# A change to a kernel

A Trainium2 kernel in raw Bass for eight cores. Each change is traced through the code before it is run; then its result is given, and at the end why.

## The inputs

From the reference program:

~~~python
kernel_name = 'mk_seq_preln_d1_jaxref_1024_b41d9e'
def setup_inputs(seed: int = 0):
    np.random.seed(seed)
    _w = jnp.asarray
    def _L0_attn_setup():
        import jax, jax.numpy as jnp
        import numpy as np
        BLOCK = 1024
        def _block_cumsum_flat(x):
            shape = x.shape
            flat = x.reshape(-1, BLOCK)
            y = jnp.cumsum(flat, axis=-1)
            return y.reshape(shape)
        key = jax.random.key(seed)
        k1, k2, k3 = jax.random.split(key, 3)
        b, s, h = (8, 4096, 1024)
        x = jax.random.normal(k1, (b, s, h), dtype=jnp.float32)
        bound = 1.0 / np.sqrt(h)
        W = jax.random.uniform(k2, (h, h), dtype=jnp.float32, minval=-bound, maxval=bound)
        bias = jax.random.uniform(k3, (h,), dtype=jnp.float32, minval=-bound, maxval=bound)
        return {'x': x, 'W': W, 'bias': bias}
    _L0_attn_in = _L0_attn_setup()
    def _L0_ffn_setup():
        import jax, jax.numpy as jnp
        import numpy as np
        D_IN, D_HID = (1024, 4096)
        def _ternary(key, shape):
            return jax.random.randint(key, shape, -1, 2).astype(jnp.float32)
        def _tlin(x, w, s):
            return jnp.einsum('bsi,oi->bso', x, w) * s
        key = jax.random.key(seed)
        ks = jax.random.split(key, 12)
        inv = lambda fan: 1.0 / np.sqrt(fan).astype(np.float32)
        return {'x': jax.random.normal(ks[0], (4, 2048, D_IN), dtype=jnp.float32), 'w1_w': _ternary(ks[1], (D_HID, D_IN)), 'w1_s': jax.random.uniform(ks[2], (D_HID,), dtype=jnp.float32) * inv(D_IN), 'w2_w': _ternary(ks[3], (D_HID, D_IN)), 'w2_s': jax.random.uniform(ks[4], (D_HID,), dtype=jnp.float32) * inv(D_IN), 'h1_w': _ternary(ks[5], (D_HID, D_HID)), 'h1_s': jax.random.uniform(ks[6], (D_HID,), dtype=jnp.float32) * inv(D_HID), 'h2_w': _ternary(ks[7], (D_HID, D_HID)), 'h2_s': jax.random.uniform(ks[8], (D_HID,), dtype=jnp.float32) * inv(D_HID), 'w3_w': _ternary(ks[9], (D_IN, D_HID)), 'w3_s': jax.random.uniform(ks[10], (D_IN,), dtype=jnp.float32) * inv(D_HID)}
    _L0_ffn_in = _L0_ffn_setup()
    _d = {
        "L0_attn_x": _L0_attn_in["x"],
        "L0_attn_W": _L0_attn_in["W"],
        "L0_attn_bias": _L0_attn_in["bias"],
        "L0_ffn_w1_w": _L0_ffn_in["w1_w"],
        "L0_ffn_w1_s": _L0_ffn_in["w1_s"],
        "L0_ffn_w2_w": _L0_ffn_in["w2_w"],
        "L0_ffn_w2_s": _L0_ffn_in["w2_s"],
        "L0_ffn_h1_w": _L0_ffn_in["h1_w"],
        "L0_ffn_h1_s": _L0_ffn_in["h1_s"],
        "L0_ffn_h2_w": _L0_ffn_in["h2_w"],
        "L0_ffn_h2_s": _L0_ffn_in["h2_s"],
        "L0_ffn_w3_w": _L0_ffn_in["w3_w"],
        "L0_ffn_w3_s": _L0_ffn_in["w3_s"],
    }
    _x0 = _d["L0_attn_x"]
    _d["L0_attn_x"] = jax.random.normal(jax.random.fold_in(jax.random.key(seed), 1), (8, 2048, 1024), dtype=_x0.dtype)
    del _x0
    return _d
~~~

## The kernel

This version passes the check below. Parts that the changes do not touch are left out, as marked.

~~~python
import numpy as np
import ml_dtypes
import concourse.bass as bass
import concourse.mybir as mybir
from contextlib import ExitStack
from concourse.bass_utils import run_bass_kernel_spmd
BF16NP = ml_dtypes.bfloat16
F32 = mybir.dt.float32
BF16 = mybir.dt.bfloat16
AF = mybir.ActivationFunctionType
ALU = mybir.AluOpType
ADD, SUB, MUL = ALU.add, ALU.subtract, ALU.mult
P = 128
C = 1024
HT = 512
NCH = 2
TPC = NCH * C
ND = 8
INV_D = 1.0 / 1024.0
# ... lines 20 to 31 left out
def opener(n, p):
    return (OPENS_FIRST if first(n) else OPENS)[p]
# ... lines 34 to 56 left out
for _c, _first in ((0, dict(B11=1, B21=8, B22=3, B12=2, T1=2, T3=0, T2=5, T4=6, X=4, XT=7)),
                   (1, dict(B11=1, B21=2, B22=3, B12=8, T1=8, T3=4, T2=7, T4=6, X=5, XT=0))):
    PLACES[_c, "h1"] = dict(_first, free=(_first["X"], _first["XT"]))
    for _l, _n in (("h1", "h2"), ("h2", "w3")):
# ... lines 61 to 68 stand in the diff
T_NO = {}
for _t in (1, 2, 3, 4):
    _n = 0
    for _c in range(NCH):
        for _l in range(3):
            for _k in ((8, 16) if _t == 4 else [p[1] for p in H1_PARTS[_c].values()] if _l == 0 else H23_PARTS[_t]):
                _n += 1
                T_NO[_t, _c, _l, _k] = _n
# ... lines 77 to 94 stand in the diff
        return nc.dram_tensor(name, shape, dt, kind="ExternalInput").ap()
    xT = din("xT", [1024, TPC])
    wT = din("wT", [1024, 1024])
# ... lines 98 to 106 left out
    biasr = din("biasr", [1, 1024])
    ones_d = din("ones", [P, P], BF16)
    outT = nc.dram_tensor("outT", [1024, TPC], F32, kind="ExternalOutput").ap()
    x1d = nc.dram_tensor("x1d", [1024, TPC], F32, kind="Internal").ap()
# ... lines 111 to 120 stand in the diff
            return ec(nc.semaphore(name))
        sl = [sb("sl%d" % i, 8192, BF16) for i in range(9)]
# ... lines 123 to 129 stand in the diff
        sh1_sb = sb("sh1_sb", 32, F32)
# ... lines 131 to 141 stand in the diff
        s_st12 = [sem("s_st12_%d" % i) for i in range(2)]
        s_st22 = [sem("s_st22_%d" % i) for i in range(2)]
        s_b12 = [sem("s_b12_%d" % i) for i in range(2)]
        s_b22 = [sem("s_b22_%d" % i) for i in range(2)]
# ... lines 146 to 154 stand in the diff
        v_uD = sem("v_uD")
# ... lines 156 to 165 stand in the diff
        def x_t(c, i):
            return f32(sl[2 * c + i // 4], 4096 * (i % 4), C)
        def w_raw(i):
            return f32(sl[4 + i // 4], 4096 * (i % 4), C)
        def w_cum(i):
            return sl[6][:, i * C:(i + 1) * C]
        def xbf(c, i):
            return sl[7 + c][:, i * C:(i + 1) * C]
# ... lines 174 to 195 stand in the diff
        def blk(q, b):
            return raw[q % 2][:, b * 2048:(b + 1) * 2048]
        def ssum(k):
            return sums[:, {1: 0, 2: 1, 4: 2}[k] * 2048: {1: 0, 2: 1, 4: 2}[k] * 2048 + 2048]
# ... lines 200 to 203 left out
        def x_blk(c, i, h, k0=0, k1=4):
            t = sl[PLACES[c, "h1"]["X"]]
# ... lines 206 to 233 left out
        def stage12(k):
            return tmp[:, 256 * (k % 2): 256 * (k % 2) + 256].bitcast(BF16)
        def stage22(k):
            return tmp[:, 512 + 256 * (k % 2): 512 + 256 * (k % 2) + 256].bitcast(BF16)
        q_h, s1_h, u2_h = tmp[:, 1024:1536], tmp[:, 3072:3584], tmp[:, 3584:4096]
        x11, x12, x21, x22 = (tmp[:, 512 * j: 512 * j + 512] for j in range(4))
        s1a, s1b, u2_o, q_o = (tmp[:, 2048 + 512 * j: 2560 + 512 * j] for j in range(4))
        def bank(key):
            return ps[CHAIN_AT[key] % 4]
        def bank_of(n, p):
            return bank(("P", n, opener(n, p)))
# ... lines 245 to 256 stand in the diff
            if p == 5:
                return v_c12, n + 1
# ... lines 259 to 280 stand in the diff
            def spill(n, k):
                c, i = divmod(n, NU)
                j = (i - 16) % 16
                m = hidden_upto(n)
                if j < 15:
                    e.wait_ge(a_c22, m)
                    e.dma_start(out=sp22[:, j * HT:(j + 1) * HT], in_=stage22(k)).then_inc(s_st22[k % 2], 16)
                    e.wait_ge(a_c12, m + 2 * pairs_upto(n))
                    e.dma_start(out=sp12[:, j * HT:(j + 1) * HT], in_=stage12(k)).then_inc(s_st12[k % 2], 16)
                    return
                nxt = NEXT[layer_of(i)]
                done = 15 * (m // 16)
                for t in range(2):
                    e.wait_ge(s_st12[t], 16 * ((done + 1 - t) // 2))
                e.wait_ge(s_pe, PE_AT["P", n, 1])
                for t, (k0, k1) in enumerate(SPILL_PARTS):
                    e.dma_start(out=opnd(c, nxt, "B12", k0, k1), in_=sp12[:, k0 * HT:k1 * HT]).then_inc(s_b12[t], 16)
                for t in range(2):
                    e.wait_ge(s_st22[t], 16 * ((done + 1 - t) // 2))
                e.wait_ge(s_pe, PE_AT["P", n, 6])
                for t, (k0, k1) in enumerate(SPILL_PARTS):
                    e.dma_start(out=opnd(c, nxt, "B22", k0, k1), in_=sp22[:, k0 * HT:k1 * HT]).then_inc(s_b22[t], 16)
            k = 0
            for c in range(NCH):
# ... lines 305 to 316 left out
                for j in range(4):
# ... lines 318 to 332 left out
                    if j == 0 and c == 0:
                        e.wait_ge(s_xnst, 16)
                        e.wait_ge(s_pe, PE_AT["P", NU - 5, 4])
                        e.dma_start(out=sl[PLACES[1, "h1"]["X"]][:, :], in_=xnd).then_inc(s_xnld, 16)
# ... lines 337 to 345 left out
        def _(e):
            def load(q, b):
                c, g = divmod(q, NQ)
                src, r = (w12, g) if g < 8 else (h1w, g - 8) if g < 24 else (h2w, g - 24) if g < 40 else (w3w, g - 40)
                r = 4 * r + b
                e.dma_start(out=blk(q, b), in_=src[r * P:(r + 1) * P, :]).then_inc(s_w[q % 2][b], 16)
            def refill(q):
                if q + 2 >= NCH * NQ:
# ... lines 354 to 356 left out
                load(q + 2, 2)
                load(q + 2, 0)
                e.wait_ge(s_pe, PE_AT["P", n, 3])
# ... lines 360 to 377 stand in the diff
                    if n == 0:
                        e.wait_ge(s_x1[0], 128)
                        e.wait_ge(s_x1[1], 128)
                    e.wait_ge(v_c22, doubled(n))
                    e.wait_ge(a_c12, hidden_upto(n) + 2 * pairs_upto(n))
                    for h, name in enumerate(("B12", "B22")):
                        e.tensor_tensor(opnd(c, "h1", name, p), half(gate1, h), half(c22_big, h), MUL).then_inc(g_u1, 1)
                    e.wait_ge(v_c21, doubled(n))
                    for h, name in enumerate(("B11", "B21")):
                        e.tensor_tensor(opnd(c, "h1", name, p), half(gate0, h), half(c21_big, h), MUL).then_inc(g_u0, 1)
# ... lines 388 to 391 left out
        @block.tensor
        def _(e):
# ... lines 394 to 424 stand in the diff
                m.then_inc(s_pe, 1)
            def weights_ready(n, p):
# ... lines 427 to 431 left out
            def chain_ready(n, p):
                if p == opener(n, p):
# ... lines 434 to 446 left out
            def first_layer(c, pr):
                n = NU * c + pr
                q = group_of(n)
                for p in ORDER:
                    weights_ready(n, p)
                    chain_ready(n, p)
                    if pr == 0 and p in (1, 2, 3):
                        if c == 0:
                            e.wait_ge(v_xn, ND)
# ... lines 456 to 465 left out
            def operand_ready(n, p, k):
# ... lines 467 to 471 left out
                elif l == 0:
                    if k in (0, 15):
                        if p in (1, 2, 3):
                            e.wait_ge(g_u1 if p == 3 else g_u0, 2 * (16 * c + max(k + 1, 15)))
# ... lines 476 to 495 left out
            def unit(n):
                c, i = divmod(n, NU)
                q = group_of(n)
                for p in order_of(n):
                    weights_ready(n, p)
                    chain_ready(n, p)
                    for k in range(16):
                        if first(n):
                            operand_ready(n, p, k)
                        opens = p == opener(n, p) or (first(n) and p in SECOND_BANK)
                        m = e.matmul(one_bank(n, p), lhs(q, p)[:, k * P:(k + 1) * P],
# ... lines 507 to 566 stand in the diff
                if k == 1:
                    if q:
# ... lines 569 to 572 left out
                elif k == 2:
# ... lines 574 to 577 left out
                    e.tensor_tensor(ssum(2), ssum(1), blk(q, 0), SUB).then_inc(v_S[2], 1)
                elif k == 3:
                    e.wait_ge(v_S[1], q + 1)
                    e.wait_ge(w[0], 16 * (q // 2 + 1))
                    e.tensor_tensor(blk(q, 2), blk(q, 0), blk(q, 2), SUB).then_inc(v_S[3], 1)
                else:
# ... lines 584 to 587 left out
                    e.tensor_tensor(ssum(4), blk(q, 1), ssum(2), SUB).then_inc(v_S[4], 1)
            def x_sums(c):
                if c == 0:
                    e.wait_ge(v_xn, 8)
                else:
                    e.wait_ge(s_xnld, 16)
                e.tensor_tensor(x_sum3(c, 3), x_blk(c, 1, 1), x_blk(c, 0, 1), SUB).then_inc(v_X[3], 1)
                e.wait_ge(v_X[3], c + 1)
                e.tensor_tensor(x_sum3(c, 2), x_sum3(c, 3), x_blk(c, 0, 0), ADD).then_inc(v_X[2], 1)
                e.tensor_tensor(x_blk(c, 0, 1), x_blk(c, 0, 1), x_blk(c, 0, 0), SUB).then_inc(v_X[1], 1)
                e.wait_ge(v_X[2], c + 1)
                e.tensor_tensor(x_sum3(c, 4), x_blk(c, 1, 0), x_sum3(c, 2), SUB).then_inc(v_X[4], 1)
            def t3(c, layer, k0, k1):
                e.tensor_tensor(opnd(c, layer, "T3", k0, k1), opnd(c, layer, "B22", k0, k1),
                                opnd(c, layer, "B12", k0, k1), SUB).then_inc(v_T[3], 1)
# ... lines 603 to 606 left out
            def t1(c, layer, k0, k1):
                e.tensor_tensor(opnd(c, layer, "T1", k0, k1), opnd(c, layer, "B12", k0, k1),
                                opnd(c, layer, "B11", k0, k1), SUB).then_inc(v_T[1], 1)
            def t4(c, l):
                layer = ("h1", "h2", "w3")[l]
                for k0, k1 in ((0, 8), (8, 16)):
                    e.tensor_tensor(opnd(c, layer, "T4", k0, k1), opnd(c, layer, "B21", k0, k1),
                                    opnd(c, layer, "T2", k0, k1), SUB).then_inc(v_T[4], 1)
            def scale2(pr, h):
                return s2_sb[:, 2 * pr + h: 2 * pr + h + 1]
            def first_layer(c, pr):
# ... lines 618 to 628 left out
                for h in range(2):
                    e.scalar_tensor_tensor(half(q_big(c), h), half(D, h), scale2(pr, h), half(s1s_big(c), h),
                                           MUL, ADD).then_inc(v_q, 1)
# ... lines 632 to 638 left out
                if n:
                    e.wait_ge(g_u1, 2 * pairs_upto(n - 1))
# ... lines 641 to 643 left out
                for h in range(2):
                    e.scalar_tensor_tensor(half(c22_big, h), half(B, h), scale2(pr, h), half(q_big(c), h),
                                           MUL, ADD).then_inc(v_c22, 1)
# ... lines 647 to 650 left out
                if n:
                    e.wait_ge(g_u0, 2 * pairs_upto(n - 1))
                for h in range(2):
                    e.scalar_tensor_tensor(half(c21_big, h), half(B, h), scale2(pr, h), half(s1s_big(c), h),
                                           MUL, ADD).then_inc(v_c21, 1)
                if pr == 15:
                    weight_sum(group_of(n) + 1, 4)
                    weight_sum(group_of(n) + 1, 3)
                if pr in H1_PARTS[c]:
                    hidden_sums(c, *H1_PARTS[c][pr])
                if pr == 15:
                    hidden_sums(c, *H1_PARTS[c][16])
            def hidden_sums(c, k0, k1):
                e.wait_ge(g_u1, 2 * (16 * c + k1))
# ... lines 665 to 671 stand in the diff
            def hidden(n):
                c, i = divmod(n, NU)
# ... lines 674 to 750 left out
            def outputs(n):
# ... lines 752 to 782 left out
                e.scalar_tensor_tensor(x22, B, sb_, x22, MUL, ADD).then_inc(v_c22, 1)
                e.wait_ge(s_pe, PE_AT["P", n, 3])
                e.wait_ge(v_r12, outs_upto(n))
                e.scalar_tensor_tensor(x12, D, sa, x12, MUL, ADD).then_inc(v_c12, 1)
                e.wait_ge(s_pe, PE_AT["P", n, 4])
                e.wait_ge(v_r21, outs_upto(n))
                e.scalar_tensor_tensor(x21, B, sb_, x21, MUL, ADD).then_inc(v_c21, 1)
                if c == 0 and j == 1:
                    x_sums(1)
            def outputs_first(n):
# ... lines 793 to 800 left out
                e.scalar_tensor_tensor(u2_o, B, sa, s1a, MUL, ADD).then_inc(v_u2, 1)
                e.wait_ge(s_rx[1], w)
                e.scalar_tensor_tensor(x12, D, sa, x12, MUL, ADD).then_inc(v_uD, 1)
# ... lines 804 to 807 left out
                e.scalar_tensor_tensor(x11, A, sa, x11, MUL, ADD).then_inc(e_c11, 1)
# ... lines 809 to 813 left out
                e.scalar_tensor_tensor(x12, D2, sa, x12, MUL, ADD).then_inc(v_c12, 1)
                e.wait_ge(s_rx[3], w)
                e.scalar_tensor_tensor(x22, D2, sb_, x22, MUL, ADD).then_inc(v_r22, 1)
                e.wait_ge(s_pe, PE_AT["P", n, 7])
                e.scalar_tensor_tensor(q_o, B, sb_, s1b, MUL, ADD).then_inc(v_q, 1)
# ... lines 819 to 823 left out
                weight_sum(q + 1, 1)
                weight_sum(q + 1, 2)
# ... lines 826 to 834 stand in the diff
            e.tensor_tensor_scan(bsum, ones_row[0:1, :], brow, 0.0, MUL, ADD).then_inc(v_bsum, 1)
            for i in range(ND):
# ... lines 837 to 886 stand in the diff
                    if i in (16, 32):
                        hidden_first(n)
# ... lines 889 to 893 left out
                        outputs(n)
        @block.scalar
# ... lines 896 to 917 stand in the diff
                e.wait_ge(s_pe, PE_AT["P", n, 1])
                if n:
                    e.wait_ge(v_u2, n)
                    e.wait_ge(v_c21, doubled(n - 1))
                e.activation(s1_big(c), A[:, :], AF.Copy).then_inc(a_s1, 1)
                for h in range(2):
                    e.activation(half(s1s_big(c), h), half(A, h), AF.Copy,
                                 scale=s2_sb[:, 2 * pr + h: 2 * pr + h + 1]).then_inc(a_s1s, 1)
# ... lines 926 to 933 stand in the diff
                e.wait_ge(v_c12, n + 1)
                if n:
                    e.wait_ge(g_u1, 2 * pairs_upto(n - 1))
                for h in range(2):
                    e.activation(half(gate1, h), half(u2_big(c), h), AF.Silu,
                                 scale=s1_sb[:, 2 * pr + h: 2 * pr + h + 1]).then_inc(a_c12, 1)
            def hidden(n, k):
# ... lines 941 to 945 left out
                lo, hi = sh[:, j:j + 1], sh[:, 16 + j:17 + j]
# ... lines 947 to 949 left out
                e.activation(s1_h, A, AF.Copy).then_inc(a_s1, 1)
                e.wait_ge(s_pe, PE_AT["P", n, 2])
                e.activation(opnd(c, nxt, "B11", j), A, AF.Gelu, scale=lo).then_inc(e_c11, 1)
                e.wait_ge(v_c22, doubled(n))
                if i == 16:
                    e.wait_ge(g_u0, 32 * (c + 1))
                if j < 15 and k >= 2:
                    e.wait_ge(s_st22[k % 2], 16 * (k // 2))
                e.activation(stage22(k) if j < 15 else opnd(c, nxt, "B22", 15), q_h, AF.Gelu, scale=hi).then_inc(a_c22, 1)
# ... lines 959 to 961 left out
                e.activation(stage12(k) if j < 15 else opnd(c, nxt, "B12", 15), u2_h, AF.Gelu, scale=lo).then_inc(a_c12, 1)
                e.wait_ge(v_c21, doubled(n))
                e.activation(opnd(c, nxt, "B21", j), s1_h, AF.Gelu, scale=hi).then_inc(a_c21, 1)
            def outputs(n):
                j = n % NU - 48
                A = one_bank(n, 1)
                e.wait_ge(s_pe, PE_AT["P", n, 1])
                e.wait_ge(v_c21, doubled(n - 1))
# ... lines 970 to 1005 stand in the diff
                for i in range(48, NU):
                    outputs(NU * c + i)
    return nc
_NC_CACHE = None
def kernel(L0_attn_x, L0_attn_W, L0_attn_bias,
# ... lines 1011 to 1028 left out
    shared = dict(wT=wT, w12=w12, h1w=h1w, h2w=h2w, w3w=w3w,
                  s1c=col(L0_ffn_w1_s, 32), s2c=col(L0_ffn_w2_s, 32),
                  sh1c=col(L0_ffn_h1_s, 32), sh2c=col(L0_ffn_h2_s, 32), s3c=col(L0_ffn_w3_s, 8),
                  biasr=asc(np.asarray(L0_attn_bias, np.float32).reshape(1, 1024)),
# ... lines 1033 to 1045 left out
~~~

## The check

Each version is built for the chip and then run in the instruction-level simulator with its race detector on. The run must end, and the outputs must be finite and agree with the reference within bounds. A version can fail by a data race, a semaphore race, a deadlock, NaN or inf, wrong values, a read of memory that it has not written, or a refusal by the build. The simulator fills memory that was never written with NaN and refuses most reads of bytes that still belong to an earlier tile. The race detector takes semaphore waits and drains, with what follows from them, as order. Queue order serves between TensorE's matmuls and transposes, except in the row-tile case below; on another engine it does not order a compute instruction's write after an earlier compute instruction's read, whatever the distance. It also counts as data races, when nothing orders them, two engines on one PSUM bank and 32-partition quadrant, reads included; two matmuls from different row tiles of one tiling mode into one bank and quadrant; and two Pool instructions in which different Q7 cores both read or both write the same 16 partitions, the cores being counted from each operand's start partition. A wait on an engine's compute instruction covers its earlier compute instructions. Most reads of SBUF or PSUM bytes last written under another tensor's name are refused, padding included.

## Change 1, to the kernel above

~~~diff
--- before.py
+++ after.py
@@ -61,8 +61,8 @@
         _o = PLACES[_c, _l]
         PLACES[_c, _n] = dict(B11=_o["free"][0], B21=_o["free"][1], B12=_o["B11"], T1=_o["B11"], B22=_o["T2"],
                               T3=_o["T1"], T2=_o["B21"], T4=_o["T3"], free=(_o["B22"], _o["T4"]))
-H1_PARTS = ({7: (0, 2), 8: (2, 4), 9: (4, 6), 10: (6, 8), 11: (8, 10), 12: (10, 12), 13: (12, 13), 14: (13, 14),
-             15: (14, 15), 16: (15, 16)},
+H1_PARTS = ({8: (0, 2), 9: (2, 4), 10: (4, 6), 11: (6, 8), 12: (8, 10), 13: (10, 12), 14: (12, 13), 15: (13, 15),
+             16: (15, 16)},
             {pr: (pr - 1, pr) for pr in range(1, 17)})
 SPILL_PARTS = ((0, 8), (8, 15))
 H23_PARTS = {3: (8, 15, 16), 2: (8, 16), 1: (16,)}
@@ -77,18 +77,22 @@
 NEXT = {"w12": "h1", "h1": "h2", "h2": "w3"}
 RHS = {1: "B11", 2: "B21", 3: "B22", 4: "T4", 5: "T1", 6: "T2", 7: "T3"}
 def tensor_order():
-    def sums(k, c):
-        return [("S", k, c), ("SS", k, c)]
-    out = sums(1, 0) + [("H", 0, o) for o in range(6)] + sums(1, 1) + [("H", 0, 6), ("H", 0, 7)]
-    out += [("H", 1, o) for o in range(4)] + sums(2, 0) + [("H", 1, o) for o in range(4, 8)]
+    def norm(k, c):
+        return [("LN", k, c, 0), ("LN", k, c, 1)]
+    out = [("BIAS",), ("LN", 1, 0, 0), ("H0", 0), ("H0", 1), ("LN", 1, 0, 1), ("H0", 2)] + [("H", 0, o) for o in range(6)]
+    out += norm(1, 1) + [("H", 0, 6), ("H", 0, 7), ("H", 1, 0), ("H", 1, 1)] + norm(2, 0)
+    out += [("H", 1, o) for o in range(2, 8)]
     for n in range(NCH * NU):
         out += [("P", n, p) for p in order_of(n)]
-        if n == 0:
-            out += sums(2, 1)
+        if n == 1:
+            out += norm(2, 1)
     return out
 PE_AT = {k: i + 1 for i, k in enumerate(tensor_order())}
-CHAINS = [k for k in tensor_order() if k[0] != "P" or opener(k[1], k[2]) == k[2]]
+CHAINS = [k for k in tensor_order() if k[0] not in ("P", "H") or (k[0] == "H" and k[1:] not in ((0, 0), (0, 1), (0, 2)))
+          or (k[0] == "P" and opener(k[1], k[2]) == k[2])]
 CHAIN_AT = {k: i for i, k in enumerate(CHAINS)}
+for _o in range(3):
+    CHAIN_AT["H", 0, _o] = CHAIN_AT["H0", _o]
 def build_nc():
     nc = bass.Bass("TRN2", target_bir_lowering=False)
     def din(name, shape, dt=F32):
@@ -111,10 +115,8 @@
     xnd = nc.dram_tensor("xnd", [P, 8192], BF16, kind="Internal").ap()
     sp12 = nc.dram_tensor("sp12", [P, 8192], BF16, kind="Internal").ap()
     sp22 = nc.dram_tensor("sp22", [P, 8192], BF16, kind="Internal").ap()
-    bcum = nc.dram_tensor("bcum", [1, 1024], F32, kind="Internal").ap()
     with ExitStack() as stack:
         ec = stack.enter_context
-        ec(nc.allow_non_contiguous_dma(reason="the bias as columns, 4 KB once"))
         def sb(name, n, dt):
             return ec(nc.sbuf_tensor(name, [P, n], dt))
         def sem(name):
@@ -123,7 +125,6 @@
         raw = [sb("raw%d" % i, 8192, BF16) for i in range(2)]
         sums = sb("sums", 3 * 2048, BF16)
         tmp = sb("tmp", 4096, F32)
-        mean = sb("mean", HT, F32)
         ones_sb = sb("ones_sb", P, BF16)
         s1_sb = sb("s1_sb", 32, F32)
         s2_sb = sb("s2_sb", 32, F32)
@@ -131,11 +132,12 @@
         sh2_sb = sb("sh2_sb", 32, F32)
         s3_sb = sb("s3_sb", 8, F32)
         bias_sb = sb("bias_sb", 8, F32)
-        cst = sb("cst", 2, F32)
+        cst = sb("cst", 3, F32)
         ps = [ec(nc.psum_tensor("ps%d" % i, [P, C], F32)) for i in range(4)]
-        s_const, s_brow, s_bout, s_bias = sem("s_const"), sem("s_brow"), sem("s_bout"), sem("s_bias")
+        s_const, s_brow = sem("s_const"), sem("s_brow")
         s_wl = [sem("s_wl%d" % i) for i in range(ND)]
-        s_xl = [[sem("s_xl%d_%d" % (c, i)) for i in range(ND)] for c in range(NCH)]
+        s_x0l = [[sem("s_x0l%d_%d" % (h, i)) for i in range(ND)] for h in range(2)]
+        s_x1l = [sem("s_x1l%d" % i) for i in range(ND)]
         s_x1 = [sem("s_x1_%d" % c) for c in range(NCH)]
         s_xnst, s_xnld = sem("s_xnst"), sem("s_xnld")
         s_w = [[sem("s_w%d_%d" % (i, b)) for b in range(4)] for i in range(2)]
@@ -146,9 +148,9 @@
         s_rx = [sem("s_rx%d" % i) for i in range(4)]
         s_out = [sem("s_out%d" % i) for i in range(4)]
         s_pe = sem("s_pe")
-        v_set, v_bsum, v_wcum = sem("v_set"), sem("v_bsum"), sem("v_wcum")
-        v_xbf, v_mean, v_msq, v_sum, v_var = sem("v_xbf"), sem("v_mean"), sem("v_msq"), sem("v_sum"), sem("v_var")
-        v_xc, v_t, v_xb2, v_rbf, v_xn = sem("v_xc"), sem("v_t"), sem("v_xb2"), sem("v_rbf"), sem("v_xn")
+        v_set, v_bsum, v_wcum, v_bias = sem("v_set"), sem("v_bsum"), sem("v_wcum"), sem("v_bias")
+        v_xbf, v_var, v_xc, v_xn = sem("v_xbf"), sem("v_var"), sem("v_xc"), sem("v_xn")
+        v_t, v_x1 = sem("v_t"), sem("v_x1")
         v_S = {k: sem("v_S%d" % k) for k in (1, 2, 3, 4)}
         v_T = {k: sem("v_T%d" % k) for k in (1, 2, 3, 4)}
         v_X = {k: sem("v_X%d" % k) for k in (1, 2, 3, 4)}
@@ -156,10 +158,11 @@
         v_u2, v_q, v_c22, v_c12, v_c21 = sem("v_u2"), sem("v_q"), sem("v_c22"), sem("v_c12"), sem("v_c21")
         v_r12, v_r21, v_r22 = sem("v_r12"), sem("v_r21"), sem("v_r22")
         e_c11 = sem("e_c11")
-        a_sq, a_ln, a_exp, a_xb = sem("a_sq"), sem("a_ln"), sem("a_exp"), sem("a_xb")
+        a_sq, a_cast, a_mbf, a_msq = sem("a_sq"), sem("a_cast"), sem("a_mbf"), sem("a_msq")
+        a_ln, a_exp = sem("a_ln"), sem("a_exp")
         a_s1, a_s1s = sem("a_s1"), sem("a_s1s")
         a_c22, a_c12, a_c21 = sem("a_c22"), sem("a_c12"), sem("a_c21")
-        g_x1, g_u0, g_u1 = sem("g_x1"), sem("g_u0"), sem("g_u1")
+        g_u0, g_u1 = sem("g_u0"), sem("g_u1")
         block = ec(nc.Block())
         def f32(t, lo, n):
             return t[:, lo // 2: lo // 2 + 2 * n].bitcast(F32)
@@ -174,22 +177,21 @@
         def xb2(c, i):
             return sl[4 + c][:, i * C:(i + 1) * C]
         def sq(k, c, i):
-            t = sl[0] if (k, c) == (2, 1) else raw[1]
+            t = {(1, 0): raw[1], (1, 1): raw[0], (2, 0): raw[1], (2, 1): sl[0]}[k, c]
             return t[:, i * C:(i + 1) * C]
         def half(ap, h):
             return ap[:, h * HT:(h + 1) * HT]
-        def r1(c):
-            return tmp[:, c * C:(c + 1) * C]
-        def t_tmp(c, o):
-            if o % 2 == 0:
-                return tmp[:, 2048:3072]
-            return f32(sl[5], 0, C) if c == 0 else f32(sl[7], 12288, C)
-        msq = tmp[:, 3072:3584]
-        mbf = tmp[:, 3584:4096].bitcast(BF16)
-        r2 = (f32(sl[7], 0, HT), f32(sl[7], 12288, HT))
-        rbf = (sl[7][:, 1024:2048], sl[7][:, 7168:8192])
-        def var2(c, h):
-            return r2[c] if h == 0 else msq
+        def msq(k, c, h):
+            return f32(sl[8], 8192 + 2048 * h, HT) if (k, c) == (2, 1) else tmp[:, 2048 + 512 * h: 2560 + 512 * h]
+        def var(k, c, h):
+            if (k, c) == (2, 1):
+                return f32(sl[8], 12288 + 2048 * h, HT)
+            lo = C * (k == 1 and c == 1) + HT * h
+            return tmp[:, lo:lo + HT]
+        def root1(c):
+            return tmp[:, C * c: C * c + C]
+        mbf = tmp[:, 3072:3584].bitcast(BF16)
+        rbf = (tmp[:, 3584:4096].bitcast(BF16), sl[7][:, 7168:8192])
         ones_row = sums[:, 0:C]
         brow = sums[0:1, 2048:4096].bitcast(F32)
         bsum = sums[0:1, 4096:6144].bitcast(F32)
@@ -245,12 +247,14 @@
         def one_bank(n, p):
             return half(bank_of(n, p), 1 if first(n) and p in SECOND_BANK else 0)
         def read_out(key):
-            if key[0] == "S":
-                return v_mean, ln_no(key[1], key[2], 1)
-            if key[0] == "SS":
-                return v_var, ln_no(key[1], key[2], 1)
+            if key[0] == "BIAS":
+                return v_bias, 1
+            if key[0] == "LN":
+                return v_var, ln_no(*key[1:])
+            if key[0] == "H0":
+                return v_x1, key[1] + 1
             if key[0] == "H":
-                return v_t, 8 * key[1] + key[2] + 1
+                return v_x1, 8 * key[1] + key[2] + 1
             n, p = key[1], key[2]
             if p == 1:
                 return e_c11, doubled(n)
@@ -259,22 +263,28 @@
             if p == 3:
                 return v_c22, doubled(n)
             return v_c21, doubled(n)
+        def xbf_no(c, h, i):
+            return 16 + i + 1 if c else 8 * h + i + 1
+        def sq_no(k, c, h, i):
+            return 8 * h + i + 1 if (k, c) == (1, 0) else 8 + 8 * (2 * (k - 1) + c) + i + 1
+        def xc_no(k, c, h, i):
+            return 8 * h + i + 1 if (k, c) == (1, 0) else 8 + 8 * (2 * (k - 1) + c) + i + 1
         def ln_no(k, c, h):
             return 2 * {(1, 0): 0, (1, 1): 1, (2, 0): 2, (2, 1): 3}[k, c] + h + 1
         @block.sync
         def _(e):
+            e.dma_start(out=brow, in_=biasr).then_inc(s_brow, 16)
             for i in range(ND):
                 e.dma_start(out=w_raw(i), in_=wT[i * P:(i + 1) * P, :]).then_inc(s_wl[i], 16)
+            for h in range(2):
+                for i in range(ND):
+                    e.dma_start(out=half(x_t(0, i), h), in_=xT[i * P:(i + 1) * P, h * HT:(h + 1) * HT]
+                                ).then_inc(s_x0l[h][i], 16)
+            for i in range(ND):
+                e.dma_start(out=x_t(1, i), in_=xT[i * P:(i + 1) * P, C:2 * C]).then_inc(s_x1l[i], 16)
             for c in range(NCH):
                 for i in range(ND):
-                    e.dma_start(out=x_t(c, i), in_=xT[i * P:(i + 1) * P, c * C:(c + 1) * C]).then_inc(s_xl[c][i], 16)
-            e.wait_ge(v_bsum, 1)
-            e.dma_start(out=bcum, in_=bsum).then_inc(s_bout, 16)
-            e.wait_ge(s_bout, 16)
-            e.dma_start(out=bias_sb[:, :], in_=bcum.rearrange("a (t p) -> p (a t)", p=P)).then_inc(s_bias, 16)
-            for c in range(NCH):
-                for i in range(ND):
-                    e.wait_ge(g_x1, ND * c + i + 1)
+                    e.wait_ge(v_x1, ND * c + i + 1)
                     e.dma_start(out=x1d[i * P:(i + 1) * P, c * C:(c + 1) * C], in_=x_t(c, i)).then_inc(s_x1[c], 16)
             e.wait_ge(v_xn, 16)
             e.dma_start(out=xnd, in_=sl[5][:, :]).then_inc(s_xnst, 16)
@@ -360,18 +370,12 @@
                 load(q + 2, 1)
                 e.wait_ge(s_pe, PE_AT["P", n, 4])
                 load(q + 2, 3)
-            e.wait_ge(s_xl[0][ND - 1], 16)
+            e.wait_ge(s_pe, PE_AT["LN", 1, 1, 1])
             for b in (2, 3, 0, 1):
                 load(0, b)
-            for c in range(NCH):
-                for o in range(ND):
-                    e.wait_ge(v_t, ND * c + o + 1)
-                    e.wait_ge(a_xb, ND * c + o + 1)
-                    e.tensor_tensor(x_t(c, o), x_t(c, o), t_tmp(c, o), ADD).then_inc(g_x1, 1)
-                    if c == 1 and o == 4:
-                        e.wait_ge(s_pe, PE_AT["SS", 2, 0])
-                        for b in (2, 3, 0, 1):
-                            load(1, b)
+            e.wait_ge(s_pe, PE_AT["LN", 2, 0, 1])
+            for b in (2, 3, 0, 1):
+                load(1, b)
             for c in range(NCH):
                 for p in range(16):
                     n = NU * c + p
@@ -394,31 +398,40 @@
             def wait_banks(key):
                 if CHAIN_AT[key] >= 4:
                     e.wait_ge(*read_out(CHAINS[CHAIN_AT[key] - 4]))
-            def stats(k, c):
-                wait_banks(("S", k, c))
-                if (k, c) == (1, 0):
+            def bias_columns():
+                e.wait_ge(v_bsum, 1)
+                for t in range(ND):
+                    m = e.matmul(bank(("BIAS",))[:, t:t + 1], bsum[:, t * P:(t + 1) * P], cst[0:1, 2:3], start=True, stop=True)
+                m.then_inc(s_pe, 1)
+            def norm(k, c, h):
+                key = ("LN", k, c, h)
+                wait_banks(key)
+                if (k, c, h) == (1, 0, 0):
                     e.wait_ge(s_const, 96)
                 for i in range(ND):
+                    if k == 1:
+                        e.wait_ge(v_xbf, xbf_no(c, h, i))
+                    else:
+                        e.wait_ge(a_cast, ND * c + i + 1)
                     src = xbf(c, i) if k == 1 else xb2(c, i)
-                    e.wait_ge(v_xbf if k == 1 else v_xb2, ND * c + i + 1)
-                    for h in range(2):
-                        m = e.matmul(half(bank(("S", k, c)), h), ones_sb[:, :], half(src, h),
-                                     start=(i == 0), stop=(i == ND - 1))
+                    e.matmul(half(bank(key), 0), ones_sb[:, :], half(src, h), start=(i == 0), stop=(i == ND - 1))
+                    e.wait_ge(a_sq, sq_no(k, c, h, i))
+                    m = e.matmul(half(bank(key), 1), ones_sb[:, :], half(sq(k, c, i), h), start=(i == 0), stop=(i == ND - 1))
                 m.then_inc(s_pe, 1)
-                wait_banks(("SS", k, c))
+            def attn_half(c, o, h):
+                if c == 0 and o == 0 and h == 0:
+                    e.wait_ge(v_wcum, ND)
                 for i in range(ND):
-                    e.wait_ge(a_sq, ND * (2 * (k - 1) + c) + i + 1)
-                    for h in range(2):
-                        m = e.matmul(half(bank(("SS", k, c)), h), ones_sb[:, :], half(sq(k, c, i), h),
-                                     start=(i == 0), stop=(i == ND - 1))
+                    if o == 0:
+                        e.wait_ge(v_xc, xc_no(1, c, h, i))
+                    m = e.matmul(half(bank(("H", c, o)), h), w_cum(i)[:, o * P:(o + 1) * P], half(xbf(c, i), h),
+                                 start=(i == 0), stop=(i == ND - 1))
                 m.then_inc(s_pe, 1)
             def attn(c, o):
                 wait_banks(("H", c, o))
-                if c == 0 and o == 0:
-                    e.wait_ge(v_wcum, ND)
                 for i in range(ND):
                     if o == 0:
-                        e.wait_ge(v_xc, ND * c + i + 1)
+                        e.wait_ge(v_xc, xc_no(1, c, 1, i))
                     for h in range(2):
                         m = e.matmul(half(bank(("H", c, o)), h), w_cum(i)[:, o * P:(o + 1) * P], half(xbf(c, i), h),
                                      start=(i == 0), stop=(i == ND - 1))
@@ -507,60 +520,68 @@
                                      opnd(c, layer_of(i), RHS[p], k),
                                      start=(opens and k == 0), stop=(k == 15), skip_group_check=True)
                     m.then_inc(s_pe, 1)
-            stats(1, 0)
-            for o in range(6):
+            bias_columns()
+            norm(1, 0, 0)
+            for o in range(3):
+                if o == 2:
+                    norm(1, 0, 1)
+                wait_banks(("H0", o))
+                attn_half(0, o, 0)
+            for o in range(3):
+                attn_half(0, o, 1)
+            for o in range(3, 6):
                 attn(0, o)
-            stats(1, 1)
+            norm(1, 1, 0)
+            norm(1, 1, 1)
             attn(0, 6)
             attn(0, 7)
-            for o in range(4):
-                attn(1, o)
-            stats(2, 0)
-            for o in range(4, 8):
+            attn(1, 0)
+            attn(1, 1)
+            norm(2, 0, 0)
+            norm(2, 0, 1)
+            for o in range(2, 8):
                 attn(1, o)
             for c in range(NCH):
                 for pr in range(16):
                     first_layer(c, pr)
-                    if c == 0 and pr == 0:
-                        stats(2, 1)
+                    if c == 0 and pr == 1:
+                        norm(2, 1, 0)
+                        norm(2, 1, 1)
                 for i in range(16, NU):
                     unit(NU * c + i)
         @block.vector
         def _(e):
-            def mean_of(k, c):
-                for h in range(2):
-                    j = ln_no(k, c, h)
-                    e.wait_ge(s_pe, PE_AT["S", k, c])
-                    e.tensor_scalar_mul(mean[:, :], half(bank(("S", k, c)), h), INV_D).then_inc(v_mean, 1)
-                    e.wait_ge(v_mean, j)
-                    e.tensor_copy(half(mbf, h), mean[:, :]).then_inc(v_sum, 1)
-                    e.tensor_tensor(msq, mean[:, :], mean[:, :], MUL).then_inc(v_msq, 1)
-                    e.wait_ge(v_msq, j)
-                    e.wait_ge(s_pe, PE_AT["SS", k, c])
-                    e.scalar_tensor_tensor(half(r1(c), h) if k == 1 else var2(c, h), half(bank(("SS", k, c)), h),
-                                           INV_D, msq, MUL, SUB).then_inc(v_var, 1)
-                e.wait_ge(v_sum, ln_no(k, c, 1))
+            def variance(k, c, h):
+                e.wait_ge(a_msq, ln_no(k, c, h))
+                e.scalar_tensor_tensor(var(k, c, h), half(bank(("LN", k, c, h)), 1), INV_D, msq(k, c, h), MUL, SUB
+                                       ).then_inc(v_var, 1)
+            def cast(c, i, h):
+                e.wait_ge(s_x0l[h][i] if c == 0 else s_x1l[i], 16)
+                if c == 0:
+                    e.tensor_copy(half(xbf(0, i), h), half(x_t(0, i), h)).then_inc(v_xbf, 1)
+                else:
+                    e.tensor_copy(xbf(1, i), x_t(1, i)).then_inc(v_xbf, 1)
+            def center_half(i, h):
+                e.wait_ge(a_mbf, ln_no(1, 0, h))
+                e.tensor_sub(half(xbf(0, i), h), half(xbf(0, i), h), half(mbf, h)).then_inc(v_xc, 1)
             def center(k, c, i):
                 t = xbf(c, i) if k == 1 else xb2(c, i)
+                e.wait_ge(a_mbf, ln_no(k, c, 1))
                 e.tensor_sub(t, t, mbf).then_inc(v_xc, 1)
             def scaled(c, i):
-                e.wait_ge(v_xc, 16 + 8 * c + i + 1)
+                e.wait_ge(a_exp, ln_no(2, c, 1))
+                e.wait_ge(v_xc, xc_no(2, c, 1, i))
                 e.tensor_mul(xb2(c, i), xb2(c, i), rbf[c]).then_inc(v_xn, 1)
-            def root(c):
-                for h in range(2):
-                    e.wait_ge(a_exp, ln_no(2, c, h))
-                    e.tensor_copy(half(rbf[c], h), var2(c, h)).then_inc(v_rbf, 1)
-                e.wait_ge(v_rbf, 2 * c + 2)
-            def weighted(c, o):
+            def residual(c, o):
+                h = bank(("H", c, o))
                 e.wait_ge(s_pe, PE_AT["H", c, o])
-                if o < 2:
+                if o == 0:
                     e.wait_ge(a_exp, ln_no(1, c, 1))
-                if ND * c + o >= 2:
-                    e.wait_ge(g_x1, ND * c + o - 1)
-                e.tensor_tensor(t_tmp(c, o), bank(("H", c, o))[:, :], r1(c), MUL).then_inc(v_t, 1)
-            def cast2(c, o):
-                e.wait_ge(g_x1, ND * c + o + 1)
-                e.tensor_copy(xb2(c, o), x_t(c, o)).then_inc(v_xb2, 1)
+                    e.wait_ge(a_sq, sq_no(1, c, 1, ND - 1))
+                    e.wait_ge(v_xbf, xbf_no(c, 1, ND - 1))
+                e.tensor_tensor(h[:, :], h[:, :], root1(c), MUL).then_inc(v_t, 1)
+                e.wait_ge(v_t, ND * c + o + 1)
+                e.scalar_tensor_tensor(x_t(c, o), h[:, :], bias_sb[:, o:o + 1], x_t(c, o), ADD, ADD).then_inc(v_x1, 1)
             def weight_sum(q, k):
                 w = s_w[q % 2]
                 n = last_unit(q - 1) if q else None
@@ -665,7 +686,7 @@
                 e.wait_ge(g_u0, 2 * (16 * c + k1))
                 if k0 == 0 and c == 0:
                     e.wait_ge(s_xnst, 16)
-                    e.wait_ge(s_pe, PE_AT["SS", 2, 1])
+                    e.wait_ge(s_pe, PE_AT["LN", 2, 1, 1])
                 t3(c, "h1", k0, k1)
                 t2(c, "h1", k0, k1, T_NO[3, c, 0, k1])
                 t1(c, "h1", k0, k1)
@@ -826,9 +847,9 @@
                 e.wait_ge(s_pe, PE_AT["P", n, 4])
                 e.wait_ge(v_r21, outs_upto(n))
                 e.scalar_tensor_tensor(x21, B2, sb_, x21, MUL, ADD).then_inc(v_c21, 1)
-            e.wait_ge(s_const, 96)
             e.memset(cst[:, 0:1], EPS)
             e.memset(cst[:, 1:2], -0.5)
+            e.memset(cst[:, 2:3], 1.0)
             e.memset(ones_row, 1.0).then_inc(v_set, 1)
             e.wait_ge(v_set, 1)
             e.wait_ge(s_brow, 16)
@@ -837,50 +858,63 @@
                 e.wait_ge(s_wl[i], 16)
                 e.tensor_tensor_scan(w_cum(i), ones_row, w_raw(i), 0.0, MUL, ADD).then_inc(v_wcum, 1)
             for i in range(ND):
-                e.wait_ge(s_xl[0][i], 16)
-                e.tensor_copy(xbf(0, i), x_t(0, i)).then_inc(v_xbf, 1)
-            mean_of(1, 0)
+                cast(0, i, 0)
+            e.wait_ge(s_pe, PE_AT["BIAS",])
+            e.tensor_copy(bias_sb[:, :], bank(("BIAS",))[:, 0:ND]).then_inc(v_bias, 1)
+            for i in range(2):
+                cast(0, i, 1)
             for i in range(ND):
-                center(1, 0, i)
+                center_half(i, 0)
+            variance(1, 0, 0)
+            for i in range(2, ND):
+                cast(0, i, 1)
+            for i in range(3):
+                cast(1, i, 0)
             for i in range(ND):
-                e.wait_ge(s_xl[1][i], 16)
-                e.tensor_copy(xbf(1, i), x_t(1, i)).then_inc(v_xbf, 1)
+                center_half(i, 1)
+            variance(1, 0, 1)
+            for i in range(3, ND):
+                cast(1, i, 0)
+            e.wait_ge(v_bias, 1)
+            for o in range(6):
+                residual(0, o)
+            for i in range(ND):
+                center(1, 1, i)
+            for h in range(2):
+                variance(1, 1, h)
+            residual(0, 6)
+            residual(0, 7)
+            residual(1, 0)
+            residual(1, 1)
             e.wait_ge(v_wcum, ND)
-            for o in range(ND):
-                weighted(0, o)
-                if o >= 1:
-                    cast2(0, o - 1)
-                if o == 5:
-                    mean_of(1, 1)
-                if o >= 6:
-                    for i in range(4 * (o - 6), 4 * (o - 5)):
-                        center(1, 1, i)
-            cast2(0, 7)
-            e.wait_ge(s_bout, 16)
             for k in (1, 2):
                 weight_sum(0, k)
-            for o in range(ND):
-                weighted(1, o)
-                if o >= 1:
-                    cast2(1, o - 1)
-                if o == 3:
-                    mean_of(2, 0)
-                    root(0)
-                if o >= 4:
-                    for i in range(2 * (o - 4), 2 * (o - 3)):
-                        center(2, 0, i)
-                        scaled(0, i)
+            e.wait_ge(v_x1, ND)
+            for h in range(2):
+                variance(2, 0, h)
+            for i in range(ND):
+                center(2, 0, i)
+            done = 0
+            for o in (2, 3, 4):
+                residual(1, o)
+                for i in range(done, (2, 5, 8)[o - 2]):
+                    scaled(0, i)
+                done = (2, 5, 8)[o - 2]
+            residual(1, 5)
             x_sums(0)
-            cast2(1, 7)
+            residual(1, 6)
+            residual(1, 7)
+            e.wait_ge(s_const, 96)
             for c in range(NCH):
                 for pr in range(16):
                     first_layer(c, pr)
-                    if c == 0 and pr == 0:
-                        mean_of(2, 1)
-                        root(1)
-                    if c == 0 and 1 <= pr <= 4:
-                        for i in range(2 * (pr - 1), 2 * pr):
+                    if c == 0 and pr == 2:
+                        for h in range(2):
+                            variance(2, 1, h)
+                    if c == 0 and 3 <= pr <= 6:
+                        for i in range(2 * (pr - 3), 2 * (pr - 2)):
                             center(2, 1, i)
+                        for i in range(2 * (pr - 3), 2 * (pr - 2)):
                             scaled(1, i)
                 for i in range(16, NU):
                     n = NU * c + i
@@ -896,22 +930,29 @@
         def _(e):
             for dst, src in ((ones_sb, ones_d), (s1_sb, s1c), (s2_sb, s2c), (sh1_sb, sh1c), (sh2_sb, sh2c), (s3_sb, s3c)):
                 e.dma_start(out=dst[:, :], in_=src).then_inc(s_const, 16)
-            e.dma_start(out=brow, in_=biasr).then_inc(s_brow, 16)
-            e.wait_ge(s_const, 96)
             e.wait_ge(v_set, 1)
+            def square_half(i, h):
+                e.wait_ge(s_x0l[h][i], 16)
+                e.activation(half(sq(1, 0, i), h), half(x_t(0, i), h), AF.Square).then_inc(a_sq, 1)
             def square(k, c, i):
                 e.activation(sq(k, c, i), x_t(c, i), AF.Square).then_inc(a_sq, 1)
-            def roots(k, c):
-                for h in range(2):
-                    r = half(r1(c), h) if k == 1 else var2(c, h)
-                    e.wait_ge(v_var, ln_no(k, c, h))
-                    e.activation(r, r, AF.Ln, bias=cst[:, 0:1]).then_inc(a_ln, 1)
-                    e.wait_ge(a_ln, ln_no(k, c, h))
-                    e.activation(r, r, AF.Exp, scale=cst[:, 1:2]).then_inc(a_exp, 1)
-            def biased(c, i):
-                e.wait_ge(v_xbf, ND * c + i + 1)
-                e.wait_ge(a_sq, ND * c + i + 1)
-                e.activation(x_t(c, i), x_t(c, i), AF.Identity, bias=bias_sb[:, i:i + 1]).then_inc(a_xb, 1)
+            def cast2(c, o):
+                e.wait_ge(v_x1, ND * c + o + 1)
+                e.activation(xb2(c, o), x_t(c, o), AF.Copy).then_inc(a_cast, 1)
+                square(2, c, o)
+            def mean_of(k, c, h):
+                S = half(bank(("LN", k, c, h)), 0)
+                e.wait_ge(s_pe, PE_AT["LN", k, c, h])
+                if (k, c) != (1, 0):
+                    e.wait_ge(v_xc, xc_no(k, c, 0, 0) - 1)
+                e.activation(half(mbf, h), S, AF.Copy, scale=INV_D).then_inc(a_mbf, 1)
+                e.activation(msq(k, c, h), S, AF.Square, scale=INV_D).then_inc(a_msq, 1)
+            def root(k, c, h):
+                v = var(k, c, h)
+                e.wait_ge(v_var, ln_no(k, c, h))
+                e.activation(v, v, AF.Ln, bias=cst[:, 0:1]).then_inc(a_ln, 1)
+                e.wait_ge(a_ln, ln_no(k, c, h))
+                e.activation(v if k == 1 else half(rbf[c], h), v, AF.Exp, scale=cst[:, 1:2]).then_inc(a_exp, 1)
             def first_layer(c, pr):
                 n = NU * c + pr
                 A = bank_of(n, 1)
@@ -926,8 +967,6 @@
                 e.wait_ge(s_pe, PE_AT["P", n, 2])
                 if n:
                     e.wait_ge(g_u0, 2 * pairs_upto(n - 1))
-                else:
-                    e.wait_ge(g_x1, 16)
                 for h in range(2):
                     e.activation(half(gate0, h), half(A, h), AF.Silu,
                                  scale=s1_sb[:, 2 * pr + h: 2 * pr + h + 1]).then_inc(e_c11, 1)
@@ -970,36 +1009,49 @@
                 e.activation(s1a, A, AF.Copy, scale=s3_sb[:, j:j + 1]).then_inc(a_s1s, 1)
                 e.activation(s1b, A, AF.Copy, scale=s3_sb[:, 4 + j:5 + j]).then_inc(a_s1s, 1)
             for i in range(ND):
-                e.wait_ge(s_xl[0][i], 16)
-                square(1, 0, i)
-            roots(1, 0)
-            e.wait_ge(s_bias, 16)
+                square_half(i, 0)
+            mean_of(1, 0, 0)
             for i in range(ND):
-                biased(0, i)
-            e.wait_ge(s_pe, PE_AT["SS", 1, 0])
-            for i in range(ND):
-                e.wait_ge(s_xl[1][i], 16)
+                square_half(i, 1)
+            root(1, 0, 0)
+            for i in range(2):
+                e.wait_ge(s_x1l[i], 16)
                 square(1, 1, i)
-            for i in range(ND):
-                biased(1, i)
-            roots(1, 1)
-            e.wait_ge(s_pe, PE_AT["SS", 1, 1])
-            for o in range(ND):
-                e.wait_ge(g_x1, o + 1)
-                square(2, 0, o)
+            mean_of(1, 0, 1)
+            root(1, 0, 1)
+            for i in range(2, ND):
+                e.wait_ge(s_x1l[i], 16)
+                square(1, 1, i)
+            e.wait_ge(s_pe, PE_AT["LN", 1, 0, 1])
+            for o in range(4):
+                cast2(0, o)
+            for h in range(2):
+                mean_of(1, 1, h)
+            for h in range(2):
+                root(1, 1, h)
+            for o in range(4, ND):
+                cast2(0, o)
+            for h in range(2):
+                mean_of(2, 0, h)
+            for h in range(2):
+                root(2, 0, h)
             e.wait_ge(s_x1[0], 128)
-            e.wait_ge(a_sq, 3 * ND)
-            for o in range(ND):
-                if o == 4:
-                    roots(2, 0)
-                e.wait_ge(g_x1, ND + o + 1)
-                square(2, 1, o)
+            for o in range(5):
+                cast2(1, o)
+            e.wait_ge(s_const, 96)
             k = 0
             for c in range(NCH):
                 for pr in range(16):
                     first_layer(c, pr)
                     if c == 0 and pr == 0:
-                        roots(2, 1)
+                        for o in range(5, ND):
+                            cast2(1, o)
+                    if c == 0 and pr == 1:
+                        for h in range(2):
+                            mean_of(2, 1, h)
+                    if c == 0 and pr == 2:
+                        for h in range(2):
+                            root(2, 1, h)
                 for i in range(16, 48):
                     hidden(NU * c + i, k)
                     k += i % 16 < 15
~~~

### Trace

1. The diff, in order.
 - `H1_PARTS[0]` now starts at pair 8, with nine parts.
 - `tensor_order`, `CHAINS`, `CHAIN_AT`: BIAS and LN keys; `H0` halves share a bank with their `H`; the last norm moves from after n = 0 to after n = 1.
 - The `bcum` bounce, `mean` and some semaphores go; `cst` gets a third column; x loads of batch 0 come in halves.
 - `sq`, `msq`, `var`, `mbf`, `rbf` get new places in `tmp`, `raw[0]`, `sl[8]`; `root1` has the place of `r1`.
 - `read_out` and the counters are rewritten.
 - Pool loses its x1 adds; weight loads wait on LN counts.
 - PE gets `bias_columns`, `norm`, `attn_half`.
 - Vector gets `variance`, `residual`, `center_half`; its variance for (2,1) comes after pair 2.
 - ACT gets `cast2`, `mean_of`, `root`; `mean_of(2,1)` follows pair 1 and `root(2,1)` pair 2.

2. `H1_PARTS`. Keys 8 to 16 have ends 2,4,6,8,10,12,14,15,16. The call at pair 15 does (13,15) and waits `g_u1` for 2*15 = 30, which Pool reaches after pair 14; then (15,16) waits 32. `T_NO` is built from the same values in the same order. The first call waits `LN 2,1,1` before T3 goes into `sl[0]`, and `s_xnst` before T2 goes into `sl[5]`. Closed, apart from unseen lines of `operand_ready`.

3. Bias. `bsum` is fp32 on one partition, rhs `cst[0:1, 2:3]` is set to 1.0 before `v_set`, and PE waits `v_bsum`, which follows. Each of eight matmuls opens one column; by the Trainium skill's page "PSUM — Partial Sum Buffer", opening clears bits and not data, so the earlier columns stay. Vector copies columns 0 to 7 after the BIAS count and waits `v_bias` before using them. Closed.

4. Counters. `v_xc` gives 16 for (1,0), then 24, 32, 40. `mean_of(2,1,h)` waits `xc_no(2,1,0,0) - 1` = 32, so all readers of `mbf` are done. `a_sq` for c = 1, last, is 8+8+8 = 24, awaited by `residual(1,0)` before x is overwritten. `msq(1,1,h)` overwrites what `variance(1,0,h)` read, and ACT has waited `v_var` in `root(1,0,h)`. Closed.

5. Does ACT's write of `sq(2,1)` into `sl[0]` race with its own earlier reads of x there? ACT waits `s_x1[0]` 128 for the store, and `root(2,0,h)` waits `v_var`, whose Vector instruction waited `a_msq`, covering the earlier `cast2(0,o)`. Closed. `cast2(1,5..7)` now follows ACT's pair 0 and reads `sl[3]` from byte 4096, while Pool writes B22 there at 1024 bytes per pair, reaching byte 4096 at pair 4. Pool's `a_c12` wait for pair 4 covers those reads.

6. `raw[0]` receives weights after LN 1,1,1, and `raw[1]` after LN 2,0,1, the last readers of the squares. `var(2,0)` overwrites `root1(0)` after `wait_ge(v_x1, ND)`. `root1(1)` is read last by the multiply of `residual(1,7)`, whose `v_t` wait stands in the next instruction. The first-layer places inside `tmp` are in left-out lines.

7. Early bank chain, four tensors in rotation:
 - BIAS 0, LN100 1, H0 0 at 2, H0 1 at 3, LN101 4, H0 2 at 5, H(0,3) 6, H(0,4) 7, H(0,5) 8, LN110 9, LN111 10, H(0,6) 11, H(0,7) 12, H(1,0) 13, H(1,1) 14, LN200 15, LN201 16.
 - LN101 waits `v_bias`; H0 2 waits `v_var` 1; LN110 waits `v_x1` 3; H(1,0) waits `v_var` 3.
 - Vector order: six residuals of batch 0, center(1,1), variance(1,1), residuals 6 and 7. `residual(0,5)` needs H(0,5), which needs `v_var` 2, produced before the residuals. LN110 needs only residual(0,2).
 - H(1,4) at 19 waits LN200, `v_var` 5, produced by Vector before `residual(1,2)`.
 No cycle here.

8. The late part. PE runs `first_layer(0,0)`, `first_layer(0,1)`, `norm(2,1,0)`, `norm(2,1,1)`, `first_layer(0,2)`. The chain list reads: the chains of n = 1, LN210, LN211, the chains of n = 2. By `wait_banks`, a chain waits `read_out` of the one four places before. The third chain of n = 2 therefore stands four after LN210: with two chains of n = 2 before it, the places are LN210, LN211, first, second, third. It waits `v_var >= ln_no(2,1,0)` = 7.

9. How many chains does a first-layer unit open? Vector's `first_layer` reads `half(D, h)` for q and `half(B, h)` for c22 and c21, while ACT reads `A = bank_of(n, 1)`. c22 adds B to q, which already contains D, so D and B cannot be one accumulated sum. A is copied as P1 and later read after P2 for gate0. `read_out` also separates openers 1, 5, 3 and the rest. So at least three chains are opened; `OPENS` itself is left out.

10. Who raises `v_var` to 7? Only `variance(2, 1, h)`, and Vector runs it under `if c == 0 and pr == 2`, after its own `first_layer(0,2)`. That call must produce q, c22 and c21 of n = 2, from banks D and B. A comes first, since ACT waits `PE_AT["P", n, 1]` before all else and q needs `s1s_big`. The third chain is then one that Vector reads inside this call.

11. Followed on: PE stops at the third chain of n = 2, waiting for 7 while `v_var` is 6. Vector, in `first_layer(0,2)`, waits `s_pe` for a product of that chain. ACT has done `mean_of(2,1)` after pair 1, so `a_msq` is there, but it is not ACT that raises `v_var`. Can another instruction free it? Later waits on Pool and sync need `v_xn` or later pairs, so none can.

12. The earlier version as a test of the count: its norm stood after n = 0 and `mean_of(2, 1)` ran under `pr == 0`, before Vector's pair 1. There the third chain of n = 1 could be freed. The change moved PE's side by one pair and Vector's by two, and that opens the cycle.

13. Weighing. No race or build fault stands in the printed lines. The cycle between PE's third chain of n = 2 and Vector's variance of (2,1) is the same on every schedule, since both queues are in program order. The remaining doubt is the unseen `OPENS` and `chain_ready`. The forecast is a run that stops in pair 2 of the first layer.

Verdict before the run: it deadlocks (chance of passing: 13 in 100).

### Result

The version deadlocked.

~~~text
DeadlockException: Deadlock detected!
simulate(): machine quiescent with 5 timeline(s) still parked — deadlock:
  Core 0: DVE waits for PE, PE waits for DVE.
  Core 0: DVE is stuck at I-13705 (EventSemaphore, just before kernel.py:651): s_pe (Sem162) is 44 and must be >= 45. PE I-2133 (Matmult, kernel.py:476) would add 1, but comes 8 instructions after I-2125, where PE is stuck; 711 more instructions would add to it.
  Core 0: PE is stuck at I-2125 (EventSemaphore, just before kernel.py:476): v_var (Sem168) is 6 and must be >= 7. DVE I-13726 (TensorScalarPtr, kernel.py:556) would add 1, but comes 21 instructions after I-13705, where DVE is stuck; 1 more instruction would add to it.
  Core 0: SP is stuck at I-111 (EventSemaphore, just before kernel.py:290): v_xn (Sem170) is 8 and must be >= 16. DVE I-13763 (TensorTensor, kernel.py:574) would add 1, but comes 58 instructions after I-13705, where DVE is stuck; 7 more instructions would add to it.
  Core 0: PL is stuck at I-580 (EventSemaphore, just before kernel.py:388): v_c22 (Sem188) is 4 and must be >= 6. DVE I-13716 (TensorScalarPtr, kernel.py:666) would add 1, but comes 11 instructions after I-13705, where DVE is stuck; 131 more instructions would add to it.
  Core 0: ACT is stuck at I-17261 (EventSemaphore, just before kernel.py:971): s_pe (Sem162) is 44 and must be >= 46. PE I-2133 (Matmult, kernel.py:476) would add 1, but comes 8 instructions after I-2125, where PE is stuck; 711 more instructions would add to it.
~~~

## Trying a fix

Steps 8 to 11 found this: PE waits for `v_var` 7 before pair 2's third chain, while DVE waits for `s_pe` 45 inside pair 2, ahead of `variance(2, 1, h)`. The repair puts both variances after pair 1, where ACT's `mean_of` already stands.

~~~diff
--- before.py
+++ after.py
@@ -909,5 +909,5 @@
                 for pr in range(16):
                     first_layer(c, pr)
-                    if c == 0 and pr == 2:
+                    if c == 0 and pr == 1:
                         for h in range(2):
                             variance(2, 1, h)
~~~

After pair 1, Vector needs only `a_msq` 7 and 8, which follow PE's norms and ACT's pair 1; none of these needs pair 2. `v_var` then reaches 8 before pair 2's banks are reused. ACT's roots still follow. The moved writes lie in `sl[8]` from byte 12288, which Pool reaches only at pair 12. The main risk is a race in `tmp` that the deadlock hid, since the first-layer places are left out. Chance of passing: 77 in 100.

The patched version passed the check.

The run confirms the patch: moving `variance(2, 1, h)` cures the cycle; it was not run on a chip. It gives up pair 2's Vector work going ahead of the variances. Moving PE's norm, `tensor_order` and ACT's `mean_of` a pair later is another, untested place. The forecast's "only at pair 12" rests on the left-out `opnd`.

## Why change 1 failed

The deciding rule shows in the message, which places each missing increment behind the wait where its engine is stuck: an engine does not pass its own wait. Before the change, Vector's read of the norm's banks stood ahead of its next pair, which kept the rotation open. A chip would hang too, since the Trainium skill's hang-debugging page counts unsatisfiable dependencies or semaphore waits among the usual causes; not run there.

The trace in hindsight. The forecast of a deadlock was right. Steps 8 and 10 decided it: the chain distance of four, and the only writer of `v_var` 7 placed after Vector's pair 2. The patched version passed with that writer moved ahead of pair 2.

Step 2 is false: "ends 2,4,6,8,10,12,14,15,16"; the parts (12, 13) and (13, 15) make the seventh end 13. Step 11 is false where "Later waits on Pool and sync need `v_xn` or later pairs": Pool waits for `v_c22` 6 with 4 reached, which is pair 2 itself.

Steps 9 and 10 inferred the openers and Vector's reads from partly left-out lines. The message settles what the cycle needs: PE stops at pair 2's third product on `v_var` 7, and Vector waits for that product.

To carry over. When a change moves a chain's place in a rotating PSUM bank order, or moves the read that frees its bank, find the chain that reuses the bank, here four places later. Check that the engine freeing the bank issues that read before any wait that needs, directly or through another engine, the reusing chain's product or a later one.
